# A change to a kernel

A Trainium2 kernel in raw Bass. Each change is traced through the code before it is run; then its result is given, and at the end why.

## The inputs

From the reference program:

~~~python
kernel_name = 'mk_cond_seq_d1_seqx_r4_3995c1'
~~~

The reference program's inputs, by name, type and shape:

~~~text
x: float32 [8, 512, 256]
cond_2048: float32 [8, 512]
mask_BxS_ff1: float32 [8, 512]
L0_cond_norm_w: float32 [256]
L0_cond_norm_b: float32 [256]
L0_cond_q_w: float32 [256, 256]
L0_cond_q_b: float32 [256]
L0_cond_k_w: float32 [256, 256]
L0_cond_k_b: float32 [256]
L0_cond_v_w: float32 [256, 256]
L0_cond_v_b: float32 [256]
L0_cond_emb_w: float32 [512, 512]
L0_cond_emb_b: float32 [512]
L0_cond_sb_norm_w: float32 [256]
L0_cond_sb_norm_b: float32 [256]
L0_cond_out_w: float32 [256, 256]
L0_cond_out_b: float32 [256]
~~~

## The kernel

This version passes the check below. Parts that the changes do not touch are left out, as marked.

~~~python
from contextlib import ExitStack
import concourse.bass as bass
from concourse import mybir
F32 = mybir.dt.float32
BF16 = mybir.dt.bfloat16
ALU = mybir.AluOpType
ACT = mybir.ActivationFunctionType
AXIS_X = mybir.AxisListType.X
P = 128
B, T, D = 8, 512, 256
HEADS = 16
HD = D // HEADS
TE = 512
EPS = 1e-5
MASKED = 1000000.0
CH = T // P
KD = D // P
KE = TE // P
GH = 4
NG = HEADS // GH
GC = GH * HD
STEPS = NG * CH
UNITS = STEPS * GH
MAX_LEAD = 6
P_SLOTS = 4
ST_BANKS = 2
MX_BANKS = 3
JOB_BANKS = 2
PARTS = 3
ROWS_PROD = 6 * HD
ROWS_MASK = ROWS_PROD + PARTS
ROWS_ALL = ROWS_MASK + 2
VW = 32
X_DMAS = 2
WEIGHT_DMAS = 2 * KD + 2 + 2
EMB_DMAS = 6
ROW_DMAS = 7
TWO_ONES = 1.0 + 0x3F80 / 2 ** 23
MID, END = range(2)
JOBS = [
# ... lines 41 to 46 left out
EARLIER = {("proj", 1): 7, ("vproj", 1): 8, ("proj", 2): 9}
TURN_STEP = 4
EMBEDDING_STEP = 11
WARM_FIRST = {4: 4, 7: 6, 9: 2}
WARM_LAST = {0: 24, 8: 10}
X_STAT = [(0, 1), (0, 3), (1, 0), (1, 1), (1, 3)]
Y_STAT = [(3, 2), (3, 3), (4, 2), (4, 3), (5, 1)]
def jobs_at(b, step, place):
    if step < 0:
        b, step = b - 1, step + STEPS
    moved = EARLIER if isinstance(b, int) and b == -1 else {}
    return [(n, b) for n, j in enumerate(JOBS) if (moved.get(j[2:4], j[0]), j[1]) == (step, place)]
def bank_of(unit, banks):
    return unit % banks if unit < UNITS - 1 else 1
def bank_before(unit, banks):
    return next(v for v in range(unit - 1, unit - UNITS, -1) if bank_of(v % UNITS, banks) == bank_of(unit, banks))
def exists(batch):
    return not isinstance(batch, int) or 0 <= batch < B
def job_exists(kind, i, db, b):
    if kind == "cturn" and i == NG:
        return exists(b + 1)
    return exists(b + db)
def wait(engine, semaphore, count):
    if not isinstance(count, int) or count > 0:
        engine.wait_ge(semaphore, count)
def wait_apart(engine, met, semaphore, count):
    if not isinstance(count, int):
        engine.wait_ge(met, 1)
    wait(engine, semaphore, count)
def attention_layer(nc, x, cond, mask, norm_w, norm_b, q_w, q_b, k_w, k_b, v_w, v_b,
                    emb_w, emb_b, sb_w, sb_b, out_w, out_b, out):
    with ExitStack() as ctx:
        def sb(name, shape, dt=F32):
            return ctx.enter_context(nc.sbuf_tensor(name, shape, dt))
        def psum(name, shape, dt=F32):
            return ctx.enter_context(nc.psum_tensor(name, shape, dt))
        def sem(name):
            return ctx.enter_context(nc.semaphore(name))
# ... lines 85 to 97 left out
        exponent = sb("exponent", [P, CH])
# ... lines 99 to 110 left out
        mask_col = sb("mask_col", [P, CH, B])
        mask_now = sb("mask_now", [P, CH])
        warm_in = sb("warm_in", [P, T], BF16)
        x_in = sb("x_in", [P, CH, D])
        spacer = sb("spacer", [P, 1])
        x_stats = sb("x_stats", [P, CH, 6])
        x_mv = sb("x_mv", [P, CH, 2])
# ... lines 118 to 125 left out
        q_rows = sb("q_rows", [P, NG, GH, T], BF16)
        k_rows = sb("k_rows", [P, NG, GH, T], BF16)
        negmax = sb("negmax", [P, 2, GH * CH])
        max_parts = sb("max_parts", [GH * CH, 2, 2, P], BF16)
# ... lines 130 to 147 left out
        st_ps = [psum(f"st_ps{i}", [P, T]) for i in range(ST_BANKS)]
        mx_ps = [psum(f"mx_ps{i}", [P, T]) for i in range(MX_BANKS)]
        pv_ps = psum("pv_ps", [P, T])
        job_ps = [psum(f"job_ps{i}", [P, T]) for i in range(JOB_BANKS)]
        qk_dram = nc.dram_tensor("qk_dram", (NG, PARTS, HD, 2 * GH, T), BF16, kind="Internal").ap()
        mask_dram = nc.dram_tensor("mask_dram", (B, PARTS, T), BF16, kind="Internal").ap()
# ... lines 154 to 160 left out
        parts_saved = [sem(f"parts_saved{i}") for i in range(PARTS)]
        rows_filled = [sem(f"rows_filled{i}") for i in range(NG)]
        max_filled = [sem(f"max_filled{i}") for i in range(NG)]
        out_saved = sem("out_saved")
        warm_ready = sem("warm_ready")
        consts_ready = sem("consts_ready")
        q_preset = sem("q_preset")
        k_preset = sem("k_preset")
        tanh_ready = sem("tanh_ready")
        mask_turned = sem("mask_turned")
        mask_col_ready = sem("mask_col_ready")
# ... lines 172 to 181 left out
        max_ready = sem("max_ready")
        st_ready = sem("st_ready")
        pv_done = sem("pv_done")
        turned = {k: sem(f"{k}_done") for k in ("proj", "yturn", "cturn", "xturn", "hturn", "outp", "vproj")}
        max_done = sem("max_done")
# ... lines 187 to 200 left out
        x_stat_ready = sem("x_stat_ready")
        x_rstd_ready = sem("x_rstd_ready")
# ... lines 203 to 214 left out
        def batch_of(view, batch):
            return view[bass.ds(batch, 1)].rearrange("a p c f -> (a p) c f")
        def emptied(kind, i, batch):
            if kind == "proj":
                return part0_ready, NG * batch + i + 1
            if kind == "yturn":
                return y_ready, NG * batch + i + 1
            if kind == "cturn":
                return max_split, NG * batch + i + 1
            of = {"xturn": xt_ready, "vproj": v_plain_ready, "hturn": h_lin_ready, "outp": out_ready}[kind]
            return of, 2 * batch + i + 1
        def bank_freed(at, b):
            for back in range(at - JOB_BANKS, at - 2 * len(JOBS), -JOB_BANKS):
                _, _, kind, i, db = JOBS[back % len(JOBS)]
                loop_b = b + back // len(JOBS)
                if isinstance(loop_b, int) and loop_b < -1:
                    return None
                if job_exists(kind, i, db, loop_b):
                    return emptied(kind, i, loop_b + db)
            return None
        def run(engine, body, stop=B - 1):
            for b in (-1, 0, 1):
                body(b)
            with engine.Fori(2, stop) as b:
                body(b)
            for b in range(stop, B + 1):
                body(b)
        block = ctx.enter_context(nc.Block())
        @block.tensor
        def _(pe):
            def keep_warm(ps, count):
                for _ in range(count):
                    pe.matmul(ps[:, :], warm_in[:, 0:P], warm_in[:, :], start=True, stop=True)
            pe.wait_ge(warm_ready, 1)
            keep_warm(pv_ps, 8)
            pe.wait_ge(consts_ready, 1)
            pe.wait_ge(mask_loaded, 16)
            for c in range(CH):
# ... lines 253 to 255 left out
            def turn_cond():
                pe.wait_ge(silu_ready, 1)
                for k in range(KE):
                    mm = pe.transpose(st_ps[1][:, k * B:(k + 1) * B], cond_silu[:, k * P:(k + 1) * P], ident[0:B, 0:B])
                mm.then_inc(cond_turned, 1)
            def embedding(m):
                if m == 0:
                    pe.wait_ge(cond_ready, 1)
                    pe.wait_ge(emb_loaded, EMB_DMAS * 16)
                    pe.wait_ge(part0_ready, NG - 1)
                for k in range(KE):
                    mm = pe.matmul(job_ps[0][:, m * B:(m + 1) * B], w_e[:, k, m * P:(m + 1) * P], cond_t[:, k, :],
                                   start=(k == 0), stop=(k == KE - 1))
                mm.then_inc(emb_ready, 1)
            def max_unit(b, t, h):
                ahead = t + MAX_LEAD
                mb, step = (b, ahead) if ahead < STEPS else (b + 1, ahead - STEPS)
                if not exists(mb):
                    return
                g, c = step // CH, step % CH
                if c == 0 and h == 0:
                    pe.wait_ge(rows_filled[g], ROW_DMAS * 16 * (mb + 1))
                u = GH * step + h
                wait(pe, max_done, UNITS * mb + bank_before(u, MX_BANKS) + 1)
                pe.matmul(mx_ps[bank_of(u, MX_BANKS)][:, :], q_rows[0:ROWS_MASK, g, h, c * P:(c + 1) * P],
                          k_rows[0:ROWS_MASK, g, h, :], start=True, stop=True).then_inc(max_ready, 1)
            def st_unit(b, t, h):
                if not exists(b):
                    return
                g, c = t // CH, t % CH
                if c == 0 and h == 0:
                    pe.wait_ge(max_filled[g], 2 * 16 * (b + 1))
                    if isinstance(b, int) and b == 0 and g == 0:
                        pe.wait_ge(mask_col_ready, 1)
                        pe.wait_ge(cond_ready, 1)
                u = GH * t + h
                wait(pe, exp_done, UNITS * b + bank_before(u, ST_BANKS) + 1)
                pe.matmul(st_ps[bank_of(u, ST_BANKS)][:, :], k_rows[0:ROWS_ALL, g, h, c * P:(c + 1) * P],
                          q_rows[0:ROWS_ALL, g, h, :], start=True, stop=True).then_inc(st_ready, 1)
            def pv_step(b, t):
                b, t = (b, t - 1) if t else (b - 1, STEPS - 1)
                if not exists(b):
                    return
                g, c = t // CH, t % CH
                if c == 0:
                    pe.wait_ge(v_ready, NG * b + g + 1)
                    wait(pe, yt_ready, NG * b + g)
                pe.wait_ge(exp_done, UNITS * b + GH * (t + 1))
                for h in range(GH):
                    mm = pe.matmul(pv_ps[VW * h:VW * (h + 1), :], v_rows[:, c, g * GH + h, :], probs[:, t % P_SLOTS, h, :],
                                   start=(c == 0), stop=(c == CH - 1), tile_position=(0, VW * h), skip_group_check=True)
                mm.then_inc(pv_done, 1)
            def job(at, b):
                _, _, kind, i, db = JOBS[at]
                if not job_exists(kind, i, db, b):
                    return
                ps, d = job_ps[at % JOB_BANKS], b + db
                freed = bank_freed(at, b)
                if isinstance(b, int) and b == 0 and at == JOB_BANKS:
                    pe.wait_ge(setup_done, 1)
                if freed:
                    wait(pe, *freed)
                if kind == "proj":
                    if isinstance(d, int) and d == 0 and i == 0:
                        pe.wait_ge(weights_loaded, WEIGHT_DMAS * 16)
                    pe.wait_ge(xt_ready, KD * (d + 1))
                    for k in range(KD):
                        mm = pe.matmul(ps[:, :], w_qk[:, k, i, :], x_norm_t[:, k, :], start=(k == 0), stop=(k == KD - 1))
                elif kind == "vproj":
                    pe.wait_ge(xt_ready, KD * (d + 1))
                    for c in range(2):
                        tok = (2 * i + c) * P
                        for k in range(KD):
                            mm = pe.matmul(ps[:, c * D:(c + 1) * D], x_norm_t[:, k, tok:tok + P], w_v[:, k, :],
                                           start=(k == 0), stop=(k == KD - 1))
                elif kind == "xturn":
                    pe.wait_ge(x_norm_ready, CH * (d + 1))
                    for c in range(CH):
                        mm = pe.transpose(ps[:, c * P:(c + 1) * P], x_norm[:, c, i * P:(i + 1) * P], ident[:, :])
                elif kind == "cturn":
                    pe.wait_ge(max_done, GH * CH * (NG * d + i + 1))
                    mm = pe.transpose(ps[0:GH * CH, 0:P], negmax[:, i % 2, :], ident[:, :])
                elif kind == "yturn":
                    pe.wait_ge(yt_ready, NG * d + i + 1)
                    for c in range(CH):
                        mm = pe.transpose(ps[:, c * P:(c + 1) * P], y_t[:, c * P:(c + 1) * P], ident[:, :])
                elif kind == "hturn":
                    pe.wait_ge(y_norm_ready, CH * (d + 1))
                    for c in range(CH):
                        mm = pe.transpose(ps[:, c * P:(c + 1) * P], y_norm[:, c, i * P:(i + 1) * P], ident[:, :])
                else:
                    pe.wait_ge(h_ready, KD * (d + 1))
                    for c in range(2):
                        tok = (2 * i + c) * P
                        for k in range(KD):
                            mm = pe.matmul(ps[:, c * D:(c + 1) * D], h_t[:, k, tok:tok + P], w_o[:, k, :],
                                           start=(k == 0), stop=(k == KD - 1))
                mm.then_inc(turned[kind], 1)
            def body(b):
                for t in range(STEPS):
                    for h in range(GH):
                        if h == GH // 2:
                            pv_step(b, t)
                            for n, at_b in jobs_at(b, t, MID):
                                job(n, at_b)
                        max_unit(b, t, h)
                        st_unit(b, t, h)
                        if isinstance(b, int) and b == -1 and t + MAX_LEAD >= STEPS:
                            keep_warm(pv_ps, 1)
                    for n, at_b in jobs_at(b, t, END):
                        job(n, at_b)
                    if isinstance(b, int) and b == -1 and t == TURN_STEP:
                        turn_cond()
                    if isinstance(b, int) and b == -1 and 0 <= t - EMBEDDING_STEP < 2 * KD:
                        embedding(t - EMBEDDING_STEP)
                    if isinstance(b, int) and b == -1 and t in WARM_FIRST:
                        keep_warm(pv_ps, WARM_FIRST[t])
                    if isinstance(b, int) and b == B and t in WARM_LAST:
                        keep_warm(mx_ps[0], WARM_LAST[t])
            run(pe, body)
        @block.scalar
        def _(act):
            act.wait_ge(cond_loaded, 16)
            act.activation(cond_tanh[:, :], cond_in[:, :], ACT.Tanh, scale=0.5).then_inc(tanh_ready, 1)
            act.wait_ge(norm_loaded, 2 * 16)
            def exp_unit(b, t, h):
                if not exists(b):
                    return
                u = GH * t + h
                if h == 0:
                    wait(act, pv_done, STEPS * b + t - P_SLOTS + 1)
                act.wait_ge(st_ready, UNITS * b + u + 1)
                act.activation(probs[:, t % P_SLOTS, h, :], st_ps[bank_of(u, ST_BANKS)][:, :], ACT.Exp).then_inc(exp_done, 1)
            def read_job(at, b, half):
                _, _, kind, i, db = JOBS[at]
# ... lines 391 to 393 left out
                if kind == "proj" and half == 1:
                    wait(act, parts_saved[0], 16 * (NG * d + i))
                    act.activation(qk_parts[:, 0, :], ps[:, :], ACT.Identity,
                                   bias=qkb_col[:, i:i + 1]).then_inc(part0_ready, 1)
# ... lines 398 to 402 left out
                elif kind == "proj":
                    act.wait_ge(turned["proj"], NG * d + i + 1)
                    wait(act, rest_ready, NG * d + i)
                    act.activation(qk_full[:, :], ps[:, :], ACT.Identity, bias=qkb_col[:, i:i + 1])
                elif kind == "xturn":
                    act.wait_ge(turned["xturn"], KD * d + i + 1)
                    wait(act, turned["proj"], NG * d)
                    act.activation(x_norm_t[:, i, :], ps[:, :], ACT.Identity, bias=nb_col[:, i:i + 1],
                                   scale=nw_col[:, i:i + 1]).then_inc(xt_ready, 1)
                elif kind == "vproj":
                    act.wait_ge(turned["vproj"], 2 * d + i + 1)
                    wait(act, v_biased_ready, NG * d)
                    act.copy(v_plain[:, 2 * i:2 * i + 2, :], ps[:, :].rearrange("p (c f) -> p c f", f=D)
                             ).then_inc(v_plain_ready, 1)
                elif kind == "hturn":
                    act.wait_ge(turned["hturn"], KD * d + i + 1)
                    act.wait_ge(mod_ready, d + 1)
                    wait(act, h_ready, KD * d)
                    act.activation(h_tanh[:, i, :], ps[:, :], ACT.Tanh, bias=mod_now[:, 1, i:i + 1],
                                   scale=mod_now[:, 0, i:i + 1])
                elif kind == "cturn":
                    g = i % NG
                    act.wait_ge(max_split, NG * d + i + 1)
                    for part in range(2):
                        act.dma_start(
                            q_rows[ROWS_MASK + part:ROWS_MASK + part + 1, g, :, :].rearrange(
                                "p h (c t) -> p (h c) t", t=P),
                            max_parts[:, i % 2, part:part + 1, :]).then_inc(max_filled[g], 16)
            def yt_copy(b, t):
                n = t // CH - 1
                b, g = (b, n) if n >= 0 else (b - 1, NG - 1)
                if not exists(b):
                    return
                act.wait_ge(pv_done, STEPS * b + CH * (g + 1))
                wait(act, turned["yturn"], NG * b + g)
                act.copy(y_t[:, :], pv_ps[:, :]).then_inc(yt_ready, 1)
            def body(b):
                for t in range(STEPS):
                    exp_unit(b, t, 0)
                    exp_unit(b, t, 1)
                    for n, at_b in jobs_at(b, t - 1, END):
                        read_job(n, at_b, 1)
                    if t % CH == 0:
                        yt_copy(b, t)
                    for n, at_b in jobs_at(b, t, MID):
                        if JOBS[n][2] != "cturn":
                            read_job(n, at_b, 0)
                    exp_unit(b, t, 2)
                    exp_unit(b, t, 3)
                    for n, at_b in jobs_at(b, t, MID):
                        read_job(n, at_b, 0 if JOBS[n][2] == "cturn" else 1)
                    for n, at_b in jobs_at(b, t, END):
                        read_job(n, at_b, 0)
            run(act, body)
        @block.vector
        def _(dve):
            dve.memset(warm_in[:, :].bitcast(F32), 0.0).then_inc(warm_ready, 1)
            dve.memset(k_rows[ROWS_PROD:P, 0:NG // 2, :, :].bitcast(F32), TWO_ONES)
            def mask_rows():
                dve.wait_ge(mask_loaded, 16)
                dve.tensor_scalar(mask_bias[:, :], mask_in[:, :], -1.0, MASKED, ALU.add, ALU.mult).then_inc(setup_chain, 1)
                dve.wait_ge(setup_chain, 2)
                dve.tensor_copy(mask_parts[:, 0, :], mask_bias[:, :]).then_inc(setup_chain, 1)
                dve.wait_ge(setup_chain, 3)
                dve.tensor_tensor(mask_rest[:, 0, :], mask_bias[:, :], mask_parts[:, 0, :], ALU.subtract).then_inc(setup_chain, 1)
                dve.wait_ge(setup_chain, 4)
                dve.tensor_copy(mask_parts[:, 1, :], mask_rest[:, 0, :]).then_inc(setup_chain, 1)
                dve.wait_ge(setup_chain, 5)
                dve.tensor_tensor(mask_rest[:, 1, :], mask_rest[:, 0, :], mask_parts[:, 1, :], ALU.subtract).then_inc(setup_chain, 1)
                dve.wait_ge(setup_chain, 6)
                dve.tensor_copy(mask_parts[:, 2, :], mask_rest[:, 1, :]).then_inc(maskp_ready, 1)
                dve.memset(k_rows[ROWS_PROD:P, NG // 2:NG, :, :].bitcast(F32), TWO_ONES).then_inc(k_preset, 1)
            def silu_of_cond():
                dve.wait_ge(tanh_ready, 1)
                dve.scalar_tensor_tensor(cond_tanh[:, :], cond_tanh[:, :], 1.0, cond_in[:, :], ALU.add, ALU.mult
                                         ).then_inc(setup_chain, 1)
                dve.wait_ge(setup_chain, 1)
                dve.tensor_scalar(cond_silu[:, :], cond_tanh[:, :], 0.5, None, ALU.mult).then_inc(silu_ready, 1)
                dve.wait_ge(mask_turned, 1)
                dve.tensor_copy(mask_col[:, :, :], st_ps[0][:, 0:CH * B].rearrange("p (c b) -> p c b", b=B)
                                ).then_inc(mask_col_ready, 1)
            def embedding():
                dve.wait_ge(emb_ready, 2 * KD)
                for m in range(2 * KD):
                    dve.tensor_scalar(emb_t[:, m, :], job_ps[0][:, m * B:(m + 1) * B], eb_col[:, m:m + 1],
                                      1.0 if m < KD else 0.0, ALU.add, ALU.add).then_inc(setup_chain, 1)
                dve.wait_ge(setup_chain, 6 + 2 * KD)
                for k in range(KD):
                    dve.tensor_scalar(mod_full[:, 0, k, :], emb_t[:, k, :], sbw_col[:, k:k + 1], None, ALU.mult)
                    dve.scalar_tensor_tensor(mod_full[:, 1, k, :], emb_t[:, k, :], sbb_col[:, k:k + 1], emb_t[:, KD + k, :],
                                             ALU.mult, ALU.add).then_inc(setup_chain, 1)
                dve.wait_ge(setup_chain, 6 + 3 * KD)
                dve.tensor_scalar(mod_half[:, :, :, :], mod_full[:, :, :, :], 0.5, None, ALU.mult).then_inc(setup_done, 1)
            def max_unit(b, t, h):
                ahead = t + MAX_LEAD
                mb, step = (b, ahead) if ahead < STEPS else (b + 1, ahead - STEPS)
                if not exists(mb):
                    return
                g, c = step // CH, step % CH
                if c == 0 and h == 0:
                    wait(dve, turned["cturn"], NG * mb + g - 1)
                dve.wait_ge(max_ready, UNITS * mb + GH * step + h + 1)
                dve.tensor_reduce(negmax[:, g % 2, h * CH + c:h * CH + c + 1], mx_ps[bank_of(GH * step + h, MX_BANKS)][:, :],
                                  AXIS_X, ALU.max, negate=True).then_inc(max_done, 1)
            def stats(src, raw, c):
                dve.bn_stats(raw[:, c, :], src[:, c, :]).then_inc(bn_ready, 1)
            def moments(raw, mv, negmean, vareps, ready, nth):
                dve.wait_ge(bn_ready, 2 * CH * nth + CH)
                dve.memset(spacer[:, :], 0.0)
                for c in range(CH):
                    dve.bn_aggr(mv[:, c, :], raw[:, c, :]).then_inc(bn_ready, 1)
                dve.wait_ge(bn_ready, 2 * CH * (nth + 1))
                dve.tensor_scalar(negmean[:, :], mv[:, :, 0], -1.0, None, ALU.mult)
                dve.tensor_scalar(vareps[:, :], mv[:, :, 1], EPS, None, ALU.add).then_inc(ready, 1)
            def half_norm(src, dst, negmean, rstd, rstd_ready, norm_ready, d):
                dve.wait_ge(rstd_ready, d + 1)
                for c in range(CH // 2, CH):
                    dve.tensor_scalar(dst[:, c, :], src[:, c, :], negmean[:, c:c + 1], rstd[:, c:c + 1],
                                      ALU.add, ALU.mult).then_inc(norm_ready, 1)
            def split_max(at, b):
# ... lines 523 to 526 left out
                dve.wait_ge(turned["cturn"], n + 1)
                if not isinstance(b, int) or n >= 2:
                    lap, slot = (b, i - 2) if i >= 2 else (b - 1, i - 2 + NG)
                    dve.wait_ge(max_filled[slot], 2 * 16 * (lap + 1))
                dve.tensor_copy(max_parts[:, i % 2, 0, :], ps[0:GH * CH, 0:P]).then_inc(split_chain, 1)
                dve.wait_ge(split_chain, n + 1)
                dve.tensor_tensor(max_parts[:, i % 2, 1, :], ps[0:GH * CH, 0:P], max_parts[:, i % 2, 0, :],
                                  ALU.subtract).then_inc(max_split, 1)
            def read_job(at, b):
                _, _, kind, i, db = JOBS[at]
                if not job_exists(kind, i, db, b):
                    return
                ps, d = job_ps[at % JOB_BANKS], b + db
                if kind == "yturn":
                    by_head = ps[:, :].rearrange("p (c h w) -> p c h w", h=GH, w=VW)
                    dve.wait_ge(turned["yturn"], NG * d + i + 1)
                    wait(dve, y_ready, NG * d + i)
                    dve.reciprocal(y_recip[:, :, :], by_head[:, :, :, HD]).then_inc(recip_ready, 1)
                    dve.wait_ge(recip_ready, NG * d + i + 1)
                    wait(dve, y_norm_ready, CH * d)
                    dve.tensor_tensor(y[:, :, i * GC:(i + 1) * GC].rearrange("p c (h l) -> p c h l", l=HD),
                                      by_head[:, :, :, 0:HD],
                                      y_recip[:, :, :].unsqueeze(3).broadcast_to((P, CH, GH, HD)),
                                      ALU.mult).then_inc(y_ready, 1)
                elif kind == "outp":
                    dve.wait_ge(turned["outp"], 2 * d + i + 1)
                    dve.wait_ge(res_ready, d + 1)
                    wait(dve, out_saved, 2 * 16 * d)
                    dve.tensor_tensor(out_sb[:, 2 * i:2 * i + 2, :], ps[:, :].rearrange("p (c f) -> p c f", f=D),
                                      x_res[:, 2 * i:2 * i + 2, :], ALU.add).then_inc(out_ready, 1)
            def late_job(at, b):
                _, _, kind, i, db = JOBS[at]
                if not job_exists(kind, i, db, b):
# ... lines 560 to 597 left out
            def body(b):
                for t in range(STEPS):
                    for h in range(GH):
                        max_unit(b, t, h)
                        if h == 0:
                            for n, at_b in jobs_at(b, t - 1, END):
                                read_job(n, at_b)
                        if h == 1:
                            for n, at_b in jobs_at(b, t, MID):
                                if JOBS[n][2] == "cturn":
                                    split_max(n, at_b)
                            for n, at_b in jobs_at(b, t - 2, END):
                                late_job(n, at_b)
                        x_stat(b, t, h)
                        y_stat(b, t, h)
                    if t == 1 and isinstance(b, int) and b == -1:
                        silu_of_cond()
                        mask_rows()
                    if t == TURN_STEP and isinstance(b, int) and b == -1:
                        dve.wait_ge(cond_turned, 1)
                        dve.tensor_copy(cond_t[:, :, :], st_ps[1][:, 0:KE * B].rearrange("p (k b) -> p k b", b=B)).then_inc(cond_ready, 1)
                    if t == 0 and isinstance(b, int) and b == 0:
                        embedding()
            def nth_stats(b, which):
                if not isinstance(b, int):
                    return 2 * b + which
                return sum(exists(i + 1) + exists(i - 1) for i in range(-1, b)) + (which if exists(b + 1) else 0)
            run(dve, body)
        @block.gpsimd
        def _(pool):
            pool.memset(ident[:, :], 1.0).then_inc(pool_chain, 1)
            pool.memset(exponent[:, :], -0.5)
            pool.wait_ge(pool_chain, 1)
            pool.affine_select(ident[:, :], ident[:, :], pattern=[[-1, P]], compare_op=ALU.is_equal, fill=0.0,
                               base=0, channel_multiplier=1).then_inc(consts_ready, 1)
            pool.wait_ge(consts_ready, 1)
            pool.memset(q_rows[ROWS_PROD:P, :, :, :].bitcast(F32), TWO_ONES).then_inc(q_preset, 1)
            pool.wait_ge(q_preset, 1)
            def presets():
                pool.memset(v_rows[:, :, :, :], 0.0).then_inc(pool_chain, 1)
                pool.wait_ge(pool_chain, 2)
                pool.memset(v_rows[:, :, :, HD:HD + 1], 1.0).then_inc(pool_chain, 1)
                pool.wait_ge(pool_chain, 3)
            def norm(src, dst, negmean, vareps, rstd, stat_ready, rstd_ready, norm_ready, d, chunks):
                pool.wait_ge(stat_ready, d + 1)
                pool.tensor_tensor(rstd[:, :], vareps[:, :], exponent[:, :], ALU.pow).then_inc(rstd_ready, 1)
                wait_apart(pool, consts_ready, rstd_ready, d + 1)
                for c in range(chunks):
                    pool.tensor_scalar(dst[:, c, :], src[:, c, :], negmean[:, c:c + 1], rstd[:, c:c + 1],
                                       ALU.add, ALU.mult).then_inc(norm_ready, 1)
            def take_rest(b, i, db):
                if not exists(b + db):
                    return
                n = NG * (b + db) + i
                pool.wait_ge(part0_ready, n + 1)
                wait(pool, part1_ready, n)
                wait(pool, part2_ready, n)
                pool.tensor_tensor(qk_rest[:, :], qk_full[:, :], qk_parts[:, 0, :], ALU.subtract).then_inc(rest_ready, 1)
            def take_part2(b, i, db):
                if not exists(b + db):
                    return
                n = NG * (b + db) + i
                pool.wait_ge(part1_ready, n + 1)
                wait(pool, parts_saved[2], 16 * n)
                pool.tensor_tensor(qk_parts[:, 2, :], qk_rest[:, :], qk_parts[:, 1, :], ALU.subtract).then_inc(part2_ready, 1)
            def values(b, g):
# ... lines 664 to 677 left out
            def body(b):
                if exists(b + 1):
                    wait(pool, turned["xturn"], KD * (b + 1))
                    norm(x_in, x_norm, x_negmean, x_vareps, x_rstd, x_stat_ready, x_rstd_ready, x_norm_ready, b + 1,
                         CH // 2 if isinstance(b, int) and b == -1 else CH)
                if isinstance(b, int) and b == -1:
                    presets()
                take_rest(b, 3, 0)
                take_part2(b, 3, 0)
                if exists(b - 1):
                    wait(pool, turned["hturn"], KD * (b - 1))
                    norm(y, y_norm, y_negmean, y_vareps, y_rstd, y_stat_ready, y_rstd_ready, y_norm_ready, b - 1,
                         CH // 2 if isinstance(b, int) and b == B else CH)
                    wait(pool, h_lin_ready, KD * (b - 1))
                    if isinstance(b, int) and b == 1:
                        pool.wait_ge(setup_done, 1)
                    pool.tensor_copy(mod_now[:, :, :], mod_half[:, :, :, bass.ds(b - 1, 1)].rearrange("p a k b -> p a (k b)")
                                     ).then_inc(mod_ready, 1)
                values(b, 3)
                if exists(b + 1):
                    if isinstance(b, int) and b == -1:
                        pool.wait_ge(mask_col_ready, 1)
                    wait_apart(pool, consts_ready, v_ready, NG * (b + 1))
                    pool.tensor_copy(mask_now[:, :], mask_col[:, :, bass.ds(b + 1, 1)].rearrange("p c b -> p (c b)")
                                     ).then_inc(now_ready, 1)
                take_rest(b, 0, 1)
                take_part2(b, 0, 1)
                if exists(b - 1):
                    pool.wait_ge(res_loaded, 16 * b)
                    pool.tensor_tensor(x_res[:, :, :], x_res[:, :, :],
                                       ob_row[:, :].unsqueeze(1).broadcast_to((P, CH, D)), ALU.add).then_inc(res_ready, 1)
                take_rest(b, 1, 1)
                take_part2(b, 1, 1)
                if exists(b + 1):
                    pool.wait_ge(now_ready, b + 2)
                values(b + 1, 0)
                take_rest(b, 2, 1)
                take_part2(b, 2, 1)
                values(b + 1, 1)
                values(b + 1, 2)
            run(pool, body)
        @block.sync
        def _(sp):
            for c in range(X_DMAS):
                sp.dma_start(x_in[:, 2 * c:2 * c + 2, :], batch_of(x_dram, 0)[:, 2 * c:2 * c + 2, :]).then_inc(x_loaded, 16)
            with nc.allow_non_contiguous_dma(reason="small vectors, once"):
                for dst, src in ((nb_col, norm_b), (nw_col, norm_w)):
                    sp.dma_start(dst[:, :], src.rearrange("(k p) -> p k", p=P)).then_inc(norm_loaded, 16)
                sp.dma_start(cond_in[:, :], cond[:, :]).then_inc(cond_loaded, 16)
                sp.dma_start(mask_in[:, :], mask[:, :]).then_inc(mask_loaded, 16)
                loads = [(w_qk[:, k, :, n * GC:(n + 1) * GC], w[k * P:(k + 1) * P, :].rearrange("p (g c) -> p g c", c=GC))
                         for k in range(KD) for n, w in enumerate((q_w, k_w))]
# ... lines 730 to 734 left out
                for dst, src in loads:
                    sp.dma_start(dst, src).then_inc(weights_loaded, 16)
                loads = [(sbw_col[:, :], sb_w.rearrange("(k p) -> p k", p=P)),
                         (sbb_col[:, :], sb_b.rearrange("(k p) -> p k", p=P)),
# ... lines 739 to 743 left out
                for dst, src in loads:
                    sp.dma_start(dst, src).then_inc(emb_loaded, 16)
            sp.wait_ge(maskp_ready, 1)
            sp.dma_start(mask_dram[:, :, :], mask_parts[:, :, :]).then_inc(mask_saved, 16)
            sp.wait_ge(mask_saved, 16)
            sp.wait_ge(q_preset, 1)
            sp.wait_ge(k_preset, 1)
            def spread(b, i, db):
                d = b + db
                if not exists(d):
                    return
                n = NG * d + i
                q_src, k_src = (qk_dram[i, :, :, m * GH:(m + 1) * GH, :].rearrange("s l h t -> s l (h t)") for m in range(2))
                def save(part, ready):
                    sp.wait_ge(ready, n + 1)
                    sp.dma_start(qk_dram[i, part].rearrange("l h t -> h l t"), qk_parts[:, part, :]
                                 ).then_inc(parts_saved[part], 16)
                def fill(part):
                    sp.wait_ge(parts_saved[part], 16 * (n + 1))
                    first, count = (0, 3, 5)[part], PARTS - part
                    sp.dma_start(k_rows[first * HD:(first + count) * HD, i, :, :].rearrange("p h t -> p (h t)"),
                                 k_src[part:part + 1].broadcast_to((count, HD, GH * T))).then_inc(rows_filled[i], 16)
                    first, count = (5, 3, 0)[part], part + 1
                    sp.dma_start(q_rows[first * HD:(first + count) * HD, i, :, :].rearrange("p h t -> p (h t)"),
                                 q_src[0:count]).then_inc(rows_filled[i], 16)
                save(0, part0_ready)
                sp.dma_start(k_rows[ROWS_PROD:ROWS_MASK, i, :, :],
                             mask_dram[bass.ds(d, 1)].rearrange("a s t -> (a s) t").unsqueeze(1).broadcast_to(
                                 (PARTS, GH, T))).then_inc(rows_filled[i], 16)
                save(1, part1_ready)
                save(2, part2_ready)
                fill(0)
                fill(1)
                fill(2)
            def body(b):
                if exists(b - 1):
                    wait_apart(sp, maskp_ready, out_ready, 2 * (b - 1))
                    sp.dma_start(x_res[:, :, :], batch_of(x_dram, b - 1)).then_inc(res_loaded, 16)
                spread(b, 3, 0)
                spread(b, 0, 1)
                if exists(b + 2):
                    wait_apart(sp, maskp_ready, x_norm_ready, CH * (b + 2))
                    for c in range(X_DMAS):
                        sp.dma_start(x_in[:, 2 * c:2 * c + 2, :], batch_of(x_dram, b + 2)[:, 2 * c:2 * c + 2, :]
                                     ).then_inc(x_loaded, 16)
                spread(b, 1, 1)
                for i in range(2):
                    if exists(b - 1):
                        wait_apart(sp, maskp_ready, out_ready, 2 * (b - 1) + i + 1)
                        sp.dma_start(batch_of(out_dram, b - 1)[:, 2 * i:2 * i + 2, :], out_sb[:, 2 * i:2 * i + 2, :]
                                     ).then_inc(out_saved, 16)
                    if i == 0:
                        spread(b, 2, 1)
            run(sp, body, B - 2)
            sp.wait_ge(out_saved, 2 * 16 * B)
_INS = ["x", "cond_2048", "mask_BxS_ff1", "L0_cond_norm_w", "L0_cond_norm_b", "L0_cond_q_w", "L0_cond_q_b",
        "L0_cond_k_w", "L0_cond_k_b", "L0_cond_v_w", "L0_cond_v_b", "L0_cond_emb_w", "L0_cond_emb_b",
        "L0_cond_sb_norm_w", "L0_cond_sb_norm_b", "L0_cond_out_w", "L0_cond_out_b"]
def kernel(**inputs):
# ... lines 803 to 808 left out
    for name in _INS:
        a = _np.ascontiguousarray(inputs[name])
        arrays[f"in_{name}"] = a
        args.append(nc.dram_tensor(f"in_{name}", a.shape, _mybir.dt.from_np(a.dtype), kind="ExternalInput").ap())
    args.append(nc.dram_tensor("out_0", (B, T, D), F32, kind="ExternalOutput").ap())
# ... lines 814 to 817 left out
~~~

## The check

Each version is built for the chip and then run in the instruction-level simulator with its race detector on. The run must end, and the outputs must be finite and agree with the reference within bounds. A version can fail by a data race, a semaphore race, a deadlock, NaN or inf, wrong values, a read of memory that it has not written, or a refusal by the build. The simulator fills memory that was never written with NaN and refuses most reads of bytes that still belong to an earlier tile.

## Change 1, to the kernel above

~~~diff
--- before.py
+++ after.py
@@ -27,14 +27,22 @@
 MX_BANKS = 3
 JOB_BANKS = 2
 PARTS = 3
-ROWS_PROD = 6 * HD
-ROWS_MASK = ROWS_PROD + PARTS
-ROWS_ALL = ROWS_MASK + 2
+HALF = 64
+MAIN = 3 * HD
+MASK_AT = MAIN
+MAX_AT = MASK_AT + PARTS
+MAIN_ALL = MAX_AT + 2
+MAIN_BASE = (0, HALF)
+REST_BASE = (MAIN_ALL, HALF - MAIN)
+ROWS_ALL = (MAIN_ALL + MAIN, HALF + MAIN_ALL)
+ORDER = (0, 2, 1, 3)
 VW = 32
 X_DMAS = 2
 WEIGHT_DMAS = 2 * KD + 2 + 2
 EMB_DMAS = 6
-ROW_DMAS = 7
+ROW_DMAS = 14
+MAX_DMAS = 4
+PRESET_DMAS = 6
 TWO_ONES = 1.0 + 0x3F80 / 2 ** 23
 MID, END = range(2)
 JOBS = [
@@ -111,6 +119,8 @@
         mask_col = sb("mask_col", [P, CH, B])
         mask_now = sb("mask_now", [P, CH])
         warm_in = sb("warm_in", [P, T], BF16)
+        ones_in = sb("ones_in", [HD, 2 * T], BF16)
+        zeros_in = sb("zeros_in", [HD, 2 * T], BF16)
         x_in = sb("x_in", [P, CH, D])
         spacer = sb("spacer", [P, 1])
         x_stats = sb("x_stats", [P, CH, 6])
@@ -164,8 +174,8 @@
         out_saved = sem("out_saved")
         warm_ready = sem("warm_ready")
         consts_ready = sem("consts_ready")
-        q_preset = sem("q_preset")
-        k_preset = sem("k_preset")
+        ones_ready = sem("ones_ready")
+        rows_preset = sem("rows_preset")
         tanh_ready = sem("tanh_ready")
         mask_turned = sem("mask_turned")
         mask_col_ready = sem("mask_col_ready")
@@ -267,31 +277,37 @@
                     mm = pe.matmul(job_ps[0][:, m * B:(m + 1) * B], w_e[:, k, m * P:(m + 1) * P], cond_t[:, k, :],
                                    start=(k == 0), stop=(k == KE - 1))
                 mm.then_inc(emb_ready, 1)
-            def max_unit(b, t, h):
+            def max_pair(b, t, j):
                 ahead = t + MAX_LEAD
                 mb, step = (b, ahead) if ahead < STEPS else (b + 1, ahead - STEPS)
                 if not exists(mb):
                     return
                 g, c = step // CH, step % CH
-                if c == 0 and h == 0:
+                if c == 0 and j == 0:
                     pe.wait_ge(rows_filled[g], ROW_DMAS * 16 * (mb + 1))
-                u = GH * step + h
-                wait(pe, max_done, UNITS * mb + bank_before(u, MX_BANKS) + 1)
-                pe.matmul(mx_ps[bank_of(u, MX_BANKS)][:, :], q_rows[0:ROWS_MASK, g, h, c * P:(c + 1) * P],
-                          k_rows[0:ROWS_MASK, g, h, :], start=True, stop=True).then_inc(max_ready, 1)
-            def st_unit(b, t, h):
+                u = GH * step + j
+                freed = max(bank_before(u, MX_BANKS), bank_before(u + 1, MX_BANKS))
+                wait(pe, max_done, UNITS * mb + freed + 1)
+                for half in range(2):
+                    h, base = ORDER[j + half], MAIN_BASE[half]
+                    pe.matmul(mx_ps[bank_of(u + half, MX_BANKS)][:, :],
+                              q_rows[base:base + MAX_AT, g, h, c * P:(c + 1) * P],
+                              k_rows[base:base + MAX_AT, g, h, :], start=True, stop=True,
+                              tile_position=(base, 0)).then_inc(max_ready, 1)
+            def st_unit(b, t, j):
                 if not exists(b):
                     return
                 g, c = t // CH, t % CH
-                if c == 0 and h == 0:
-                    pe.wait_ge(max_filled[g], 2 * 16 * (b + 1))
+                if c == 0 and j == 0:
+                    pe.wait_ge(max_filled[g], MAX_DMAS * 16 * (b + 1))
                     if isinstance(b, int) and b == 0 and g == 0:
                         pe.wait_ge(mask_col_ready, 1)
                         pe.wait_ge(cond_ready, 1)
-                u = GH * t + h
+                u, h = GH * t + j, ORDER[j]
+                rows = ROWS_ALL[h // 2]
                 wait(pe, exp_done, UNITS * b + bank_before(u, ST_BANKS) + 1)
-                pe.matmul(st_ps[bank_of(u, ST_BANKS)][:, :], k_rows[0:ROWS_ALL, g, h, c * P:(c + 1) * P],
-                          q_rows[0:ROWS_ALL, g, h, :], start=True, stop=True).then_inc(st_ready, 1)
+                pe.matmul(st_ps[bank_of(u, ST_BANKS)][:, :], k_rows[0:rows, g, h, c * P:(c + 1) * P],
+                          q_rows[0:rows, g, h, :], start=True, stop=True).then_inc(st_ready, 1)
             def pv_step(b, t):
                 b, t = (b, t - 1) if t else (b - 1, STEPS - 1)
                 if not exists(b):
@@ -353,13 +369,14 @@
                 mm.then_inc(turned[kind], 1)
             def body(b):
                 for t in range(STEPS):
-                    for h in range(GH):
-                        if h == GH // 2:
+                    for j in range(GH):
+                        if j == GH // 2:
                             pv_step(b, t)
                             for n, at_b in jobs_at(b, t, MID):
                                 job(n, at_b)
-                        max_unit(b, t, h)
-                        st_unit(b, t, h)
+                        if j % 2 == 0:
+                            max_pair(b, t, j)
+                        st_unit(b, t, j)
                         if isinstance(b, int) and b == -1 and t + MAX_LEAD >= STEPS:
                             keep_warm(pv_ps, 1)
                     for n, at_b in jobs_at(b, t, END):
@@ -375,14 +392,23 @@
             run(pe, body)
         @block.scalar
         def _(act):
+            act.wait_ge(ones_ready, 2)
+            for side, at, count in ((q_rows, MASK_AT, PARTS), (k_rows, MAX_AT, 2)):
+                for half in range(2):
+                    act.dma_start(side[MAIN_BASE[half] + at:MAIN_BASE[half] + at + count, :, 2 * half:2 * half + 2, :]
+                                  .rearrange("p g h t -> p g (h t)"),
+                                  ones_in[0:count, :].unsqueeze(1).broadcast_to((count, NG, 2 * T))).then_inc(rows_preset, 16)
+            for side in (q_rows, k_rows):
+                act.dma_start(side[0:HD, :, 2:4, :].rearrange("p g h t -> p g (h t)"),
+                              zeros_in[:, :].unsqueeze(1).broadcast_to((HD, NG, 2 * T))).then_inc(rows_preset, 16)
             act.wait_ge(cond_loaded, 16)
             act.activation(cond_tanh[:, :], cond_in[:, :], ACT.Tanh, scale=0.5).then_inc(tanh_ready, 1)
             act.wait_ge(norm_loaded, 2 * 16)
-            def exp_unit(b, t, h):
+            def exp_unit(b, t, j):
                 if not exists(b):
                     return
-                u = GH * t + h
-                if h == 0:
+                u, h = GH * t + j, ORDER[j]
+                if j == 0:
                     wait(act, pv_done, STEPS * b + t - P_SLOTS + 1)
                 act.wait_ge(st_ready, UNITS * b + u + 1)
                 act.activation(probs[:, t % P_SLOTS, h, :], st_ps[bank_of(u, ST_BANKS)][:, :], ACT.Exp).then_inc(exp_done, 1)
@@ -424,10 +450,13 @@
                     g = i % NG
                     act.wait_ge(max_split, NG * d + i + 1)
                     for part in range(2):
-                        act.dma_start(
-                            q_rows[ROWS_MASK + part:ROWS_MASK + part + 1, g, :, :].rearrange(
-                                "p h (c t) -> p (h c) t", t=P),
-                            max_parts[:, i % 2, part:part + 1, :]).then_inc(max_filled[g], 16)
+                        for half in range(2):
+                            row = MAIN_BASE[half] + MAX_AT + part
+                            act.dma_start(
+                                q_rows[row:row + 1, g, 2 * half:2 * half + 2, :].rearrange(
+                                    "p h (c t) -> p (h c) t", t=P),
+                                max_parts[2 * CH * half:2 * CH * (half + 1), i % 2, part:part + 1, :]
+                            ).then_inc(max_filled[g], 16)
             def yt_copy(b, t):
                 n = t // CH - 1
                 b, g = (b, n) if n >= 0 else (b - 1, NG - 1)
@@ -457,7 +486,8 @@
         @block.vector
         def _(dve):
             dve.memset(warm_in[:, :].bitcast(F32), 0.0).then_inc(warm_ready, 1)
-            dve.memset(k_rows[ROWS_PROD:P, 0:NG // 2, :, :].bitcast(F32), TWO_ONES)
+            dve.memset(ones_in[:, :].bitcast(F32), TWO_ONES).then_inc(ones_ready, 1)
+            dve.memset(zeros_in[:, :].bitcast(F32), 0.0).then_inc(ones_ready, 1)
             def mask_rows():
                 dve.wait_ge(mask_loaded, 16)
                 dve.tensor_scalar(mask_bias[:, :], mask_in[:, :], -1.0, MASKED, ALU.add, ALU.mult).then_inc(setup_chain, 1)
@@ -471,7 +501,6 @@
                 dve.tensor_tensor(mask_rest[:, 1, :], mask_rest[:, 0, :], mask_parts[:, 1, :], ALU.subtract).then_inc(setup_chain, 1)
                 dve.wait_ge(setup_chain, 6)
                 dve.tensor_copy(mask_parts[:, 2, :], mask_rest[:, 1, :]).then_inc(maskp_ready, 1)
-                dve.memset(k_rows[ROWS_PROD:P, NG // 2:NG, :, :].bitcast(F32), TWO_ONES).then_inc(k_preset, 1)
             def silu_of_cond():
                 dve.wait_ge(tanh_ready, 1)
                 dve.scalar_tensor_tensor(cond_tanh[:, :], cond_tanh[:, :], 1.0, cond_in[:, :], ALU.add, ALU.mult
@@ -493,16 +522,16 @@
                                              ALU.mult, ALU.add).then_inc(setup_chain, 1)
                 dve.wait_ge(setup_chain, 6 + 3 * KD)
                 dve.tensor_scalar(mod_half[:, :, :, :], mod_full[:, :, :, :], 0.5, None, ALU.mult).then_inc(setup_done, 1)
-            def max_unit(b, t, h):
+            def max_unit(b, t, j):
                 ahead = t + MAX_LEAD
                 mb, step = (b, ahead) if ahead < STEPS else (b + 1, ahead - STEPS)
                 if not exists(mb):
                     return
-                g, c = step // CH, step % CH
-                if c == 0 and h == 0:
+                g, c, h = step // CH, step % CH, ORDER[j]
+                if c == 0 and j == 0:
                     wait(dve, turned["cturn"], NG * mb + g - 1)
-                dve.wait_ge(max_ready, UNITS * mb + GH * step + h + 1)
-                dve.tensor_reduce(negmax[:, g % 2, h * CH + c:h * CH + c + 1], mx_ps[bank_of(GH * step + h, MX_BANKS)][:, :],
+                dve.wait_ge(max_ready, UNITS * mb + GH * step + j + 1)
+                dve.tensor_reduce(negmax[:, g % 2, h * CH + c:h * CH + c + 1], mx_ps[bank_of(GH * step + j, MX_BANKS)][:, :],
                                   AXIS_X, ALU.max, negate=True).then_inc(max_done, 1)
             def stats(src, raw, c):
                 dve.bn_stats(raw[:, c, :], src[:, c, :]).then_inc(bn_ready, 1)
@@ -527,7 +556,7 @@
                 dve.wait_ge(turned["cturn"], n + 1)
                 if not isinstance(b, int) or n >= 2:
                     lap, slot = (b, i - 2) if i >= 2 else (b - 1, i - 2 + NG)
-                    dve.wait_ge(max_filled[slot], 2 * 16 * (lap + 1))
+                    dve.wait_ge(max_filled[slot], MAX_DMAS * 16 * (lap + 1))
                 dve.tensor_copy(max_parts[:, i % 2, 0, :], ps[0:GH * CH, 0:P]).then_inc(split_chain, 1)
                 dve.wait_ge(split_chain, n + 1)
                 dve.tensor_tensor(max_parts[:, i % 2, 1, :], ps[0:GH * CH, 0:P], max_parts[:, i % 2, 0, :],
@@ -631,8 +660,6 @@
             pool.affine_select(ident[:, :], ident[:, :], pattern=[[-1, P]], compare_op=ALU.is_equal, fill=0.0,
                                base=0, channel_multiplier=1).then_inc(consts_ready, 1)
             pool.wait_ge(consts_ready, 1)
-            pool.memset(q_rows[ROWS_PROD:P, :, :, :].bitcast(F32), TWO_ONES).then_inc(q_preset, 1)
-            pool.wait_ge(q_preset, 1)
             def presets():
                 pool.memset(v_rows[:, :, :, :], 0.0).then_inc(pool_chain, 1)
                 pool.wait_ge(pool_chain, 2)
@@ -746,8 +773,7 @@
             sp.wait_ge(maskp_ready, 1)
             sp.dma_start(mask_dram[:, :, :], mask_parts[:, :, :]).then_inc(mask_saved, 16)
             sp.wait_ge(mask_saved, 16)
-            sp.wait_ge(q_preset, 1)
-            sp.wait_ge(k_preset, 1)
+            sp.wait_ge(rows_preset, PRESET_DMAS * 16)
             def spread(b, i, db):
                 d = b + db
                 if not exists(d):
@@ -758,23 +784,35 @@
                     sp.wait_ge(ready, n + 1)
                     sp.dma_start(qk_dram[i, part].rearrange("l h t -> h l t"), qk_parts[:, part, :]
                                  ).then_inc(parts_saved[part], 16)
-                def fill(part):
-                    sp.wait_ge(parts_saved[part], 16 * (n + 1))
-                    first, count = (0, 3, 5)[part], PARTS - part
-                    sp.dma_start(k_rows[first * HD:(first + count) * HD, i, :, :].rearrange("p h t -> p (h t)"),
-                                 k_src[part:part + 1].broadcast_to((count, HD, GH * T))).then_inc(rows_filled[i], 16)
-                    first, count = (5, 3, 0)[part], part + 1
-                    sp.dma_start(q_rows[first * HD:(first + count) * HD, i, :, :].rearrange("p h t -> p (h t)"),
-                                 q_src[0:count]).then_inc(rows_filled[i], 16)
+                def fill(side, half, first, count, source):
+                    sp.dma_start(side[first:first + count, i, 2 * half:2 * half + 2, :].rearrange("p h t -> p (h t)"),
+                                 source).then_inc(rows_filled[i], 16)
+                def of(side_at, half):
+                    at = side_at * GH + 2 * half
+                    return qk_dram[i, :, :, at:at + 2, :].rearrange("s l h t -> l s (h t)")
                 save(0, part0_ready)
-                sp.dma_start(k_rows[ROWS_PROD:ROWS_MASK, i, :, :],
-                             mask_dram[bass.ds(d, 1)].rearrange("a s t -> (a s) t").unsqueeze(1).broadcast_to(
-                                 (PARTS, GH, T))).then_inc(rows_filled[i], 16)
+                for half in range(2):
+                    row = MAIN_BASE[half] + MASK_AT
+                    sp.dma_start(k_rows[row:row + PARTS, i, 2 * half:2 * half + 2, :],
+                                 mask_dram[bass.ds(d, 1)].rearrange("a s t -> (a s) t").unsqueeze(1).broadcast_to(
+                                     (PARTS, 2, T))).then_inc(rows_filled[i], 16)
                 save(1, part1_ready)
                 save(2, part2_ready)
-                fill(0)
-                fill(1)
-                fill(2)
+                sp.wait_ge(parts_saved[0], 16 * (n + 1))
+                for half in range(2):
+                    main = MAIN_BASE[half]
+                    fill(q_rows, half, main, 2 * HD, of(0, half)[:, 0:1].broadcast_to((HD, 2, 2 * T)))
+                    fill(k_rows, half, main + 2 * HD, HD, of(1, half)[:, 0])
+                sp.wait_ge(parts_saved[1], 16 * (n + 1))
+                for half in range(2):
+                    main = MAIN_BASE[half]
+                    fill(k_rows, half, main, 2 * HD, of(1, half)[:, 0:2])
+                    fill(q_rows, half, main + 2 * HD, HD, of(0, half)[:, 1])
+                sp.wait_ge(parts_saved[2], 16 * (n + 1))
+                for half in range(2):
+                    rest = REST_BASE[half]
+                    fill(k_rows, half, rest, MAIN, of(1, half)[:, 0:PARTS])
+                    fill(q_rows, half, rest, MAIN, of(0, half)[:, ::-1])
             def body(b):
                 if exists(b - 1):
                     wait_apart(sp, maskp_ready, out_ready, 2 * (b - 1))
~~~

### Trace

1. The hunks in order.
- Constants: `ROWS_PROD/ROWS_MASK` give way to a two-half layout. `ROW_DMAS` becomes 14, and `MAX_DMAS`=4 and `PRESET_DMAS`=6 are new.
- New SBUF tiles `ones_in` and `zeros_in`, [16, 1024] BF16.
- Semaphores `q_preset/k_preset` become `ones_ready/rows_preset`.
- PE: `max_pair` issues two row-tiled matmuls; `st_unit` uses `ORDER` and `ROWS_ALL`; the body loop calls pairs.
- ACT: six preset DMAs; `exp_unit` uses `ORDER`; four max DMAs per group.
- DVE: two small memsets replace the k presets; `max_unit` uses `ORDER`; `split_max` waits on the new count.
- Pool: the q preset and its wait go.
- SP: waits on `rows_preset`; new mask and fill DMAs.

2. Layout. HD=16, so MAIN=48, MASK_AT=48, MAX_AT=51, MAIN_ALL=53, REST_BASE=(53, 16), ROWS_ALL=(101, 117).
- Heads 0,1: main 0–47, mask 48–50, max 51–52, rest 53–100.
- Heads 2,3: zeros 0–15, rest 16–63, main 64–111, mask 112–114, max 115–116.
- Both ranges are gapless, so `k_rows[0:rows...]` meets no unwritten row if every writer runs.

3. Writers of each row.
- The q mask rows and k max rows get ones from the ACT loop: 2 sides × 2 halves = 4 DMAs. Zeros go to `side[0:HD, :, 2:4]`: 2 DMAs. The total of 6 equals `PRESET_DMAS`.
- The k mask rows come from `mask_dram` and the q max rows from `max_parts`.
- `TWO_ONES` is 0x3F803F80, a pair of bf16 ones, so the bitcast memset gives ones.

4. Is the preset ordered before the PE reads? ACT waits `ones_ready` 2, which two DVE memsets supply. SP waits `rows_preset` 96, the full sum, before any row fill. PE waits `rows_filled[g]`, raised only by DMAs issued after that. This chain closes the question.

5. Fill count. Mask 2, then 4 after part 0, 4 after part 1 and 4 after part 2: 14 × 16 = 224 per batch and group. `ROW_DMAS * 16 * (mb + 1)` matches. Max DMAs: 2 parts × 2 halves = 4, matched at `st_unit` and in `split_max`.

6. Do the products pair? `of` gives [l, s, (h t)], so destination row is l*S+s. Main rows 0–31: q is q0 repeated, k is k0,k1. Main rows 32–47: q1 and k0. The rest: k is k0,k1,k2 and q reversed is q2,q1,q0. The six products are q0k0, q0k1, q1k0, q2k0, q1k1, q0k2, the same set the old rows made. Each fill reads only parts whose `parts_saved` was waited for. Source [16,2,1024] against destination [32,1024] is the mixed shape kind that the old [3,16,2048] into [48,2048] fill was, so the element counts agree.

7. Does the max now miss terms? It uses three products and the mask. The value is a per-query shift put in rows 51–52 or 115–116 and added for every key. The ones column of `v_rows`, used through `y_recip`, divides it out. A small difference between this shift and the true maximum cancels and cannot overflow exp.

8. Is each max matmul legal? Operands start at partition 0 or 64 with 51 rows, ending at 51 or 115. Both operands share the start, and `tile_position=(base, 0)` agrees with it, as the Trainium skill on TensorE requires. The output starts at partition 0, column 0.

9. Do the two row tiles ever share a PSUM bank? The Trainium skill on PSUM says different row tiles into one bank at once collide. For u=0,1 the banks are 0,1; u=2,3 give 2,0; u=60,61 give 0,1; u=62,63 give 2 and 1. They never share within a pair. Across pairs, u=2 is paired with bank 0 again (unit 0): `bank_before(3)`=0, so PE waits `max_done` ≥ 1. At u=62, before-units are 59 and 61, so it waits for 62 completed units. At u=0 of a batch, -4 and -1 give `max_done` ≥ 64·mb. Every old owner has been reduced before reuse.

10. Could the stricter wait deadlock? A pair at u now needs unit u-2 first. At step t, j=0, this is j=2 of the previous step. DVE reaches it after `split_max` for MID t-1, whose `cturn` PE issued at its own j=2 of t-1, already past. It also passes `late_job` END t-3, partly unseen, whose PE job was issued earlier. At j=2, j=0 of the same step is needed, before DVE's `read_job` of END t-1. For u=62 (t=9), j=1 is needed, following `read_job` END 8; PE issued that, and its other waits depend on older work. No cycle appears in the printed lines.

11. `ORDER` consistency. `max_pair`, DVE `max_unit`, `st_unit` and `exp_unit` all map position j to head 0,2,1,3. Counts go by j, while `negmax` columns and `probs` slots go by h. `pv_step` waits for all four of a step, and `cturn` for all sixteen of a group.

12. Max DMAs. Rows h*4+c of `max_parts` for half 0 are 0–7 and for half 1 are 8–15; each DMA moves [8,1,128] into [1,8,128]. `2 * CH * half` is 0 or 8. The concurrent max matmul reads rows up to 50 or 114, never 51–52 or 115–116.

13. Overwrite for the next batch: could fills land while PE still reads? SP still begins with `save(0, part0_ready)`. ACT raises that after `turned["proj"]`, and PE matmuls complete in program order per the Trainium skill on TensorE. The first writes into the row tiles stay behind that same wait, so the old guard still covers all partitions, including the new rest rows.

14. Removed waits. Pool loses the `q_preset` wait, but `exponent` and `ident` precede the `affine_select` whose `consts_ready` is still waited for. Is strict order across Pool cores an issue? Each core serves its own partitions, and `rstd` reads the same partition of `exponent` that it wrote. The DVE k memset had no `setup_chain` count, so later thresholds hold.

15. Legality of `of(0, half)[:, ::-1]`: a DMA source in DRAM with a negative step on the middle dim and contiguous 1024-element runs inside. Its addresses stay within parts 0–2. The Trainium skill does not say whether a DMA source may step backwards, and slicing by the builder is not shown. This stays the open point. Two new tiles add 4 KiB per partition; the full total cannot be formed.

16. Forecast. Counts, rows, banks and ordering all close on printed lines. The riskiest new access is the paired matmuls into neighbouring banks, closed by `wait(pe, max_done, UNITS * mb + freed + 1)`. Residual doubt lies in the reversed DMA slice as a possible build refusal, and in the unseen lines possibly using a removed name. A pass is the likelier result.

Verdict before the run: it passes the check (chance of passing: 77 in 100).

### Result

The version passed the check. It also gave the right result on a Trainium2 chip.

## Why change 1 passed

A near version failed with a data race:

~~~text
RaceCondition: Single-core race (core 0)
READ(exponent) without proper synchronization with prior op WRITE(exponent) which is Pool instruction #6, but this READ is only synchronized with Pool instructions through #5.
Prior Instruction I-4336 :  PL Memset out=[dt.float32@exponent_set:[[4, 128], [1, 4]]] mode=Const constant=3204448256 
Current Instruction I-4340 :  PL TensorTensor wait:S[x_stat_ready]>=1 out=[dt.float32@x_rstd_set:[[4, 128], [1, 4]]] in=[dt.float32@x_vareps_set:[[4, 128], [1, 4]], dt.float32@exponent_set:[[4, 128], [1, 4]]] op=AluOpType.pow  update:S[x_rstd_ready]++1
~~~

From that version to this one:

~~~diff
--- before.py
+++ after.py
@@ -660,4 +660,5 @@
             pool.affine_select(ident[:, :], ident[:, :], pattern=[[-1, P]], compare_op=ALU.is_equal, fill=0.0,
                                base=0, channel_multiplier=1).then_inc(consts_ready, 1)
+            pool.wait_ge(consts_ready, 1)
             def presets():
                 pool.memset(v_rows[:, :, :, :], 0.0).then_inc(pool_chain, 1)
~~~

The easiest break is Pool's setup. `pool.memset(exponent[:, :], -0.5)` carries no increment. Pool's earlier `pool.wait_ge(pool_chain, 1)` covers only the `ident` memset before it. This change deletes the `q_rows` memset and its `q_preset` wait, so `pool.wait_ge(consts_ready, 1)` after the `affine_select`, already the first wait proving that the `exponent` write is done, becomes the only one before the `pow`.

The near version lacks exactly that line. Its message names I-4336, the `exponent` memset (constant 3204448256, which is -0.5), as Pool instruction #6, and I-4340, the `pow` reading it, synchronized only through #5. `x_stat_ready` in that read's wait does not order it after Pool's own memset. With the line, the wait reaches a Pool instruction issued after #6.

The deciding rule comes from the message: the checker wants a wait even between Pool instructions in program order. The row tiles hold separately: the two matmuls of a pair use different banks, and `wait(pe, max_done, UNITS * mb + freed + 1)` frees both first.

The trace in hindsight. Step 14 decided it: `exponent` and `ident` "precede the `affine_select` whose `consts_ready` is still waited for" is the line the near version lacks. Step 10 has one false statement: "A pair at u now needs unit u-2 first" fails at u=0, where `bank_before(1)` is -1, so the pair needs unit 63 of the previous batch, j=3 of the previous step, not j=2. Step 9's wait of 64·mb is right, and no deadlock follows. The run settles the doubts of step 15 (the reversed DMA source was accepted and the tiles fit) and of step 10's unseen `late_job` lines. Step 13 rests partly on the left-out `JOBS` table without saying so: the placing of the proj jobs is not printed.

To carry over. When a change deletes a Pool memset together with its wait, check which remaining wait still covers every earlier Pool write that has no increment of its own, such as `exponent` here, before its first Pool read.
